# Start-up and PE schedule rework: packed input loads, selection blocks cleared and filled in two halves on Vector and Scalar, clock-warming matmuls from a separate zero tile, and a reordered tail of the z stage into the first products

A Trainium2 kernel in raw Bass, reviewed for correctness before it was run.

## The reference

~~~python
import numpy as np
import jax
import jax.numpy as jnp
def _softmax(x, axis=-1):
    return jax.nn.softmax(x, axis=axis)
def _gelu(x):
    return jax.nn.gelu(x, approximate=True)
def _silu(x):
    return jax.nn.silu(x)
def _sigmoid(x):
    return jax.nn.sigmoid(x)
def _layernorm(x, axis=-1, eps=1e-05):
    m = jnp.mean(x, axis=axis, keepdims=True)
    v = jnp.var(x, axis=axis, keepdims=True)
    return (x - m) / jnp.sqrt(v + eps)
def _scatter_add(tgt, idx, src, axis=0):
    return tgt.at[idx].add(src)
def _segment_sum(src, seg, n):
    return jax.ops.segment_sum(src, seg, n)
kernel_name = 'mk_cond_resid_d2_seqx_r8_1b612b'
def setup_inputs(seed: int=0):
    np.random.seed(seed)
    _w = jnp.asarray
    def _rec_inputs():
        import jax
        import jax.numpy as jnp
        _rk = jax.random.key(seed)
        x = -0.000125 + 0.9999 * jax.random.normal(jax.random.fold_in(_rk, 1), (64, 32, 512), jnp.float32)
        _lenS = 32 - jax.random.randint(jax.random.fold_in(_rk, 7), (64,), 0, max(1, 32 // 4) + 1, jnp.int32)
        _lenS2 = 32 - jax.random.randint(jax.random.fold_in(_rk, 8), (64,), 0, max(1, 32 // 4) + 1, jnp.int32)
        condB_codebook = -0.0625 + 0.715345 * jax.random.normal(jax.random.fold_in(_rk, 11), (64,), jnp.float32)
        itok_B_0_15 = jax.random.randint(jax.random.fold_in(_rk, 12), (64,), 0, 16, jnp.int32)
        return (x, condB_codebook, itok_B_0_15)
    x, condB_codebook, itok_B_0_15 = _rec_inputs()
    def _L0_cond_setup():
        import jax, jax.numpy as jnp
        import numpy as np
        GROUP = 128
        LORA_ALPHA = 32.0
        LORA_RANK = 64
        key = jax.random.key(seed)
        k1, k2, k3, k4 = jax.random.split(key, 4)
        O, I = (512, 512)
        x = jax.random.normal(k1, (4, 256, I), dtype=jnp.float32)
        weight = jax.random.normal(k2, (O, I), dtype=jnp.float32) * 0.02
        wg = weight.reshape(O, I // GROUP, GROUP)
        scale_log = jnp.log(jnp.clip(jnp.max(jnp.abs(wg), axis=2, keepdims=True), 1e-05))
        codebook = jnp.array([-1.0, -0.25, 0.0, 1.0], dtype=jnp.float32)
        lora_A = jax.random.normal(k3, (LORA_RANK, I), dtype=jnp.float32) * 0.02
        lora_B = jax.random.normal(k4, (O, LORA_RANK), dtype=jnp.float32) * 0.02
        return {'x': x, 'weight': weight, 'scale_log': scale_log, 'codebook': codebook, 'lora_A': lora_A, 'lora_B': lora_B}
    _L0_cond_all = _L0_cond_setup()
    _L0_cond_in = {k: v for k, v in _L0_cond_all.items() if k in ('weight', 'scale_log', 'lora_A', 'lora_B')}
    del _L0_cond_all
    def _L1_cond_setup():
        import jax, jax.numpy as jnp
        import numpy as np
        B, C, T = (64, 32, 512)
        S, D = (16, 32)
        key = jax.random.key(seed)
        k1, k2, k3 = jax.random.split(key, 3)
        x = jax.random.normal(k1, (B, C, T), dtype=jnp.float32)
        condition = jax.random.randint(k2, (B,), 0, S, dtype=jnp.int64)
        bound = float(np.sqrt(6.0 / C))
        weights = jax.random.uniform(k3, (S, C, D), dtype=jnp.float32, minval=-bound, maxval=bound)
        return {'x': x, 'condition': condition, 'weights': weights}
    _L1_cond_all = _L1_cond_setup()
    _L1_cond_in = {k: v for k, v in _L1_cond_all.items() if k in ('weights',)}
    del _L1_cond_all
    return {'x': x, 'condB_codebook': condB_codebook, 'itok_B_0_15': itok_B_0_15, 'L0_cond_weight': _L0_cond_in['weight'], 'L0_cond_scale_log': _L0_cond_in['scale_log'], 'L0_cond_lora_A': _L0_cond_in['lora_A'], 'L0_cond_lora_B': _L0_cond_in['lora_B'], 'L1_cond_weights': _L1_cond_in['weights']}
def reference(x, condB_codebook, itok_B_0_15, L0_cond_weight, L0_cond_scale_log, L0_cond_lora_A, L0_cond_lora_B, L1_cond_weights):
    import jax
    import jax.numpy as jnp
    def _L0_cond_ref(x, weight, scale_log, codebook, lora_A, lora_B):
        import jax, jax.numpy as jnp
        import numpy as np
        GROUP = 128
        LORA_ALPHA = 32.0
        LORA_RANK = 64
        O, I = weight.shape
        lora_delta = lora_B @ lora_A * (LORA_ALPHA / LORA_RANK)
        cb = codebook / jnp.clip(jnp.max(jnp.abs(codebook)), 1e-08)
        scale = jnp.exp(scale_log)
        wg = (weight + lora_delta).reshape(O, I // GROUP, GROUP)
        normalized = wg / scale
        thresholds = (cb[:-1] + cb[1:]) * 0.5
        idx = jnp.searchsorted(thresholds, normalized, side='left')
        quantized = cb[idx]
        w = jax.lax.stop_gradient(quantized - normalized) + normalized
        w_q = (w * scale).reshape(O, I)
        w_eff = w_q + lora_delta
        return x @ w_eff.T
    def _L1_cond_ref(x, condition, weights):
        import jax, jax.numpy as jnp
        import numpy as np
        B, C, T = (64, 32, 512)
        S, D = (16, 32)
        W = weights[condition]
        return jnp.einsum('bct,bcd->bdt', x, W)
    x = x + _L0_cond_ref(x, L0_cond_weight, L0_cond_scale_log, condB_codebook, L0_cond_lora_A, L0_cond_lora_B)
    x = x + _L1_cond_ref(x, itok_B_0_15, L1_cond_weights)
    return x
_drawn_inputs = setup_inputs
def setup_inputs(seed=0):
    import zlib
    import numpy as np
    out = dict(_drawn_inputs(seed))
    spreads = {}
    factors = {}
    for name, (base, spread) in spreads.items():
        noise = np.random.default_rng([zlib.crc32(name.encode()), seed]).standard_normal(out[name].shape)
        drawn = base * np.exp(spread * noise) if base else spread * noise
        out[name] = jnp.asarray(drawn.astype(out[name].dtype))
    for name, factor in factors.items():
        out[name] = (out[name] * factor).astype(out[name].dtype)
    return out
~~~

## The kernel before

This version passed the check below.

~~~python
from contextlib import ExitStack
import concourse.bass as bass
from concourse import mybir
ALU = mybir.AluOpType
ACT = mybir.ActivationFunctionType
F32 = mybir.dt.float32
F32R = mybir.dt.float32r
I32 = mybir.dt.int32
AX_X = mybir.AxisListType.X
P = 128
BIG = 1.5e38
SLOTS = 8
LORA_SCALE = 32.0 / 64.0
LOG2E = 1.4426950408889634
LN2_HI = 0.693359375
LN2_LO = -2.12194440e-4
ROUND = 1.5 * 2.0 ** 23 + 127.0
EXP_COEFFS = [1 / 5040.0, 1 / 720.0, 1 / 120.0, 1 / 24.0, 1 / 6.0, 0.5, 1.0]
B, C, T, O, R, L, NE = 64, 32, 512, 512, 64, 64, 16
PB = P // C
RT = B * C // P
OC = O // P
G = T // P
PAIRS = RT // 2
HD = C // 2
KINDS = 2 * NE
NB = 4
N_OUT = OC * NB
WARM_UP = 6
TURN0_AFTER = 6
N_BANKS = 8
TURN_BANK = 0
LORA_BANKS = (0, 1, 6, 7)
PICK_BANK = 7
Z_SLOTS = 3
FIRST_Z_BANK = 2
OUT_BANKS = (1, 2, 3, 4)
LAST_BANKS = (6, 7)
def build(nc, x, codebook, tokens, weight, scale_log, lora_a, lora_bt, experts, out):
    x_rows = x.rearrange("(r p) t -> p r t", p=P)
    with ExitStack() as ctx:
        def sb(name, shape, dt=F32):
            return ctx.enter_context(nc.sbuf_tensor(name, shape, dt))
        def sem(name):
            return ctx.enter_context(nc.semaphore(name))
        x_sb = sb("x_sb", [P, RT, T])
        w_sb = sb("w_sb", [P, OC, T])
        la_sb = sb("la_sb", [R, T])
        lbt_sb = sb("lbt_sb", [R, O])
        slog = sb("slog", [P, OC * G])
        cb_raw = sb("cb_raw", [P, L])
        tok_sb = sb("tok_sb", [KINDS, P], I32)
        kind_no = sb("kind_no", [KINDS, P], I32)
        chosen = sb("chosen", [KINDS + 2, P])
        halves = sb("halves", [KINDS + 2, HD * C])
        turned_pick = sb("turned_pick", [P, HD, 2, RT])
        blocks = sb("blocks", [P, RT, P])
        ident = sb("ident", [P, P])
        minus_ident = sb("minus_ident", [P, P], F32R)
        cb = sb("cb", [P, L])
        half_cb = sb("half_cb", [P, L])
        cbmax = sb("cbmax", [P, 2])
        tree = sb("tree", [P, L + 1])
        used = sb("used", [P, L])
        unused = sb("unused", [P, L])
        level = sb("level", [P, L])
        held = sb("held", [P, L + 1])
        step = sb("step", [P, L])
        slot_step = sb("slot_step", [P, L])
        step_up = sb("step_up", [P, L])
        key = sb("key", [P, L])
        match = sb("match", [P, SLOTS + 1, L])
        top = sb("top", [P, SLOTS])
        top_step = sb("top_step", [P, SLOTS])
        base = sb("base", [P, 1])
        count = sb("count", [P, 1])
        few = sb("few", [P, 1])
        count_i = sb("count_i", [P, 1], I32)
        warm_sb = sb("warm_sb", [P, 1])
        NSC = OC * G
        e_x = sb("e_x", [P, NSC])
        e_t = sb("e_t", [P, NSC])
        e_k = sb("e_k", [P, NSC])
        e_r = sb("e_r", [P, NSC])
        e_2k = sb("e_2k", [P, NSC])
        e_p = sb("e_p", [P, 2, NSC])
        scale = sb("scale", [P, OC, G])
        rscale = sb("rscale", [P, OC, G])
        delta = sb("delta", [P, OC, T])
        wg = sb("wg", [P, OC, T])
        norm = sb("norm", [P, OC, T])
        fixed = sb("fixed", [P, OC, T])
        jump = sb("jump", [P, 3, T])
        acc = sb("acc", [P, T])
        eff = sb("eff", [P, 2, T])
        one_level = sb("one_level", [P, 2])
        search = sb("search", [P, 2, T])
        m_hi = sb("m_hi", [P, OC, T], F32R)
        m_lo = sb("m_lo", [P, OC, T], F32R)
        z_hi = sb("z_hi", [P, G, RT * P], F32R)
        z_lo = sb("z_lo", [P, G, RT * P], F32R)
        out_sb = x_sb
        ps = ctx.enter_context(nc.psum_tensor("ps", [P, N_BANKS, T], F32))
        lora_a_in = sem("lora_a_in")
        lora_b_in = sem("lora_b_in")
        slog_in = sem("slog_in")
        cb_in = sem("cb_in")
        tok_in = sem("tok_in")
        w_in = [sem(f"w_in{u}") for u in range(OC)]
        x_in = [sem(f"x_in{i}") for i in range(PAIRS)]
        experts_in = sem("experts_in")
        last_rows_clear = sem("last_rows_clear")
        kinds_numbered = sem("kinds_numbered")
        diagonal_ready = sem("diagonal_ready")
        chosen_ready = sem("chosen_ready")
        pick_ready = sem("pick_ready")
        pick_turned = sem("pick_turned")
        blocks_ready = sem("blocks_ready")
        pool_block_ready = sem("pool_block_ready")
        pool_step = sem("pool_step")
        ident_ready = sem("ident_ready")
        blocks_clear = sem("blocks_clear")
        minus_ready = sem("minus_ready")
        lora_ready = sem("lora_ready")
        delta_ready = sem("delta_ready")
        levels_counted = sem("levels_counted")
        scaled = sem("scaled")
        wg_ready = [sem(f"wg_ready{u}") for u in range(OC)]
        normed = [sem(f"normed{u}") for u in range(OC)]
        fixed_made = sem("fixed_made")
        identity_added = sem("identity_added")
        fixed_ready = sem("fixed_ready")
        eff_ready = sem("eff_ready")
        turned = sem("turned")
        m_hi_ready = sem("m_hi_ready")
        m_lo_ready = sem("m_lo_ready")
        z_ready = sem("z_ready")
        z_hi_ready = sem("z_hi_ready")
        z_less_hi = sem("z_less_hi")
        z_lo_ready = sem("z_lo_ready")
        warm = sem("warm")
        out_ready = sem("out_ready")
        out_copied = sem("out_copied")
        last_copied = sem("last_copied")
        stored = sem("stored")
        dve_step = sem("dve_step")
        search_step = sem("search_step")
        level_read = sem("level_read")
        HN = T // 2
        def z_banks(p):
            first = FIRST_Z_BANK + 2 * (p % Z_SLOTS)
            return slice(first, first + 2)
        def z_bank(r):
            return ps[:, FIRST_Z_BANK + 2 * (r // 2 % Z_SLOTS) + r % 2].rearrange("p (g n) -> p g n", g=G)
        def pair(zz, p):
            return zz[:, :, 2 * p * P:2 * (p + 1) * P].rearrange("t g (s n) -> t s g n", s=2)
        def out_bank(n):
            return ps[:, OUT_BANKS[n % len(OUT_BANKS)]]
        def own_block(q):
            return blocks[q * C:(q + 1) * C, :, q * C:(q + 1) * C].rearrange("p r (h d) -> p r h d", h=2)
        def turned_block(q):
            return turned_pick[q * C:(q + 1) * C].rearrange("p d h r -> p r h d")
        turn_bank = ps[:, TURN_BANK].rearrange("p (g o) -> p g o", g=G)
        block = ctx.enter_context(nc.Block())
        @block.sync
        def _(sp):
            sp.dma_start(tok_sb[:], tokens.rearrange("(o n) -> o n", o=1).broadcast_to([KINDS, P])).then_inc(tok_in, 16)
            sp.dma_start(halves[0:KINDS], experts).then_inc(experts_in, 16)
            sp.dma_start(lbt_sb[:], lora_bt).then_inc(lora_b_in, 16)
            def load_x(i):
                sp.dma_start(x_sb[:, 2 * i:2 * i + 2], x_rows[:, 2 * i:2 * i + 2]).then_inc(x_in[i], 16)
            def load_w(u):
                sp.dma_start(w_sb[:, u], weight[u * P:(u + 1) * P]).then_inc(w_in[u], 16)
            load_x(0)
            load_w(0)
            load_x(1)
            load_x(2)
            load_w(1)
            load_x(3)
            load_x(4)
            load_w(2)
            load_w(3)
            load_x(5)
            load_x(6)
            load_x(7)
            for n in range(N_OUT - 1):
                u, b = n // NB, n % NB
                sp.wait_ge(out_copied, n + 1)
                sp.dma_start(out[u * P:(u + 1) * P, b * T:(b + 1) * T], out_sb[:, n]).then_inc(stored, 16)
            for half in range(2):
                sp.wait_ge(last_copied, half + 1)
                at = (NB - 1) * T + half * HN
                sp.dma_start(out[(OC - 1) * P:OC * P, at:at + HN],
                             out_sb[:, N_OUT - 1, half * HN:(half + 1) * HN]).then_inc(stored, 16)
            sp.wait_ge(stored, 16 * (N_OUT + 1))
        @block.gpsimd
        def _(pool):
            nc.gpsimd.memset(ident[:], 0.0).then_inc(pool_step, 1)
            pool.wait_ge(pool_step, 1)
            nc.gpsimd.affine_select(out=ident[:], in_=ident[:], compare_op=ALU.not_equal, fill=1.0, base=0,
                                    pattern=[[-1, P]], channel_multiplier=1).then_inc(ident_ready, 1)
            nc.gpsimd.iota(kind_no[:].rearrange("k (q h r) -> k q h r", q=PB, h=2),
                           pattern=[[0, PB], [-NE, 2], [0, RT]], base=0, channel_multiplier=1
                           ).then_inc(kinds_numbered, 1)
            pool.wait_ge(ident_ready, 1)
            pool.wait_ge(kinds_numbered, 1)
            pool.wait_ge(last_rows_clear, 2)
            nc.gpsimd.affine_select(out=chosen[KINDS:].rearrange("k (q h r) -> k q h r", q=PB, h=2),
                                    in_=chosen[KINDS:].rearrange("k (q h r) -> k q h r", q=PB, h=2),
                                    compare_op=ALU.not_equal, fill=1.0, base=0,
                                    pattern=[[0, PB], [-1, 2], [0, RT]], channel_multiplier=1
                                    ).then_inc(diagonal_ready, 1)
            nc.gpsimd.affine_select(out=halves[KINDS:].rearrange("k (d c) -> k d c", c=C),
                                    in_=halves[KINDS:].rearrange("k (d c) -> k d c", c=C),
                                    compare_op=ALU.not_equal, fill=1.0, base=0,
                                    pattern=[[1, HD], [-1, C]], channel_multiplier=HD).then_inc(diagonal_ready, 1)
            pool.wait_ge(diagonal_ready, 2)
            nc.gpsimd.memset(blocks[:], 0.0).then_inc(blocks_clear, 1)
            pool.wait_ge(blocks_clear, 1)
            pool.wait_ge(pick_turned, 1)
            nc.gpsimd.tensor_copy(own_block(3), turned_block(3)).then_inc(pool_block_ready, 1)
            pool.wait_ge(pool_block_ready, 1)
            searched = [0]
            def search_all(u):
                first = searched[0]
                searched[0] += 1 + 4 * L + 2 * G
                pool.wait_ge(normed[u], 1)
                nc.gpsimd.memset(search[:, 1], 0.0).then_inc(search_step, 1)
                pool.wait_ge(search_step, first + 1)
                with pool.Fori(0, L) as k:
                    nc.gpsimd.tensor_copy(one_level[:, 0:1], tree[:, bass.ds(k, 1)]).then_inc(search_step, 1)
                    nc.gpsimd.tensor_copy(one_level[:, 1:2], step[:, bass.ds(k, 1)]).then_inc(search_step, 1)
                    pool.wait_ge(search_step, k * 4 + (first + 3))
                    pool.sem_inc(level_read, 1)
                    nc.gpsimd.tensor_scalar(search[:, 0], norm[:, u], one_level[:, 0:1], one_level[:, 1:2],
                                            ALU.is_gt, ALU.mult).then_inc(search_step, 1)
                    pool.wait_ge(search_step, k * 4 + (first + 4))
                    nc.gpsimd.tensor_tensor(search[:, 1], search[:, 1], search[:, 0], ALU.add
                                            ).then_inc(search_step, 1)
                    pool.wait_ge(search_step, k * 4 + (first + 5))
                    pool.sem_inc(level_read, 1)
                for g in range(G):
                    group = slice(g * P, (g + 1) * P)
                    nc.gpsimd.tensor_scalar(search[:, 0, group], search[:, 1, group], scale[:, u, g:g + 1], None,
                                            ALU.mult).then_inc(search_step, 1)
                pool.wait_ge(search_step, first + 1 + 4 * L + G)
                for g in range(G):
                    group = slice(g * P, (g + 1) * P)
                    nc.gpsimd.tensor_tensor(fixed[:, u, group], fixed[:, u, group], search[:, 0, group], ALU.add
                                            ).then_inc(search_step, 1)
                pool.wait_ge(search_step, searched[0])
            def complete(u):
                pool.wait_ge(fixed_made, u + 1)
                own = fixed[:, u, u * P:(u + 1) * P]
                nc.gpsimd.tensor_tensor(own, own, ident[:], ALU.add).then_inc(identity_added, 1)
                pool.wait_ge(identity_added, u + 1)
            pool.wait_ge(levels_counted, 1)
            used_levels = pool.value_load(count_i[0:1, 0:1], min_val=1, max_val=L)
            with pool.If(used_levels > SLOTS + 1):
                for u in range(OC):
                    complete(u)
                    search_all(u)
                    pool.sem_inc(fixed_ready, 1)
            with pool.If(used_levels <= SLOTS + 1):
                for u in range(OC):
                    complete(u)
                    pool.sem_inc(fixed_ready, 1)
        @block.scalar
        def _(act):
            act.dma_start(slog[:], scale_log).then_inc(slog_in, 16)
            act.dma_start(cb_raw[:], codebook.rearrange("(o l) -> o l", o=1).broadcast_to([P, L])
                          ).then_inc(cb_in, 16)
            act.dma_start(la_sb[:], lora_a).then_inc(lora_a_in, 16)
            act.wait_ge(ident_ready, 1)
            nc.scalar.activation(warm_sb[:], ident[:, 0:1], ACT.Copy).then_inc(warm, 1)
            nc.scalar.activation(minus_ident[:], ident[:], ACT.Copy, scale=-1.0).then_inc(minus_ready, 1)
            act.wait_ge(blocks_clear, 1)
            act.wait_ge(pick_turned, 1)
            nc.scalar.activation(own_block(2), turned_block(2), ACT.Copy).then_inc(blocks_ready, 1)
            for u in range(OC):
                act.wait_ge(lora_ready, u + 1)
                nc.scalar.activation(delta[:, u], ps[:, LORA_BANKS[u]], ACT.Copy, scale=LORA_SCALE
                                     ).then_inc(delta_ready, 1)
            def high_z(p):
                act.wait_ge(z_ready, p + 1)
                nc.scalar.activation(pair(z_hi, p), ps[:, z_banks(p)].rearrange("t s (g n) -> t s g n", g=G), ACT.Copy
                                     ).then_inc(z_hi_ready, 1)
            def low_z(p):
                act.wait_ge(z_less_hi, p + 1)
                nc.scalar.activation(pair(z_lo, p), ps[:, z_banks(p)].rearrange("t s (g n) -> t s g n", g=G), ACT.Copy
                                     ).then_inc(z_lo_ready, 1)
            def normalize(u):
                act.wait_ge(scaled, 1)
                act.wait_ge(wg_ready[u], 1)
                for g in range(G):
                    group = slice(g * P, (g + 1) * P)
                    last = nc.scalar.activation(norm[:, u, group], wg[:, u, group], ACT.Copy, scale=rscale[:, u, g:g + 1])
                last.then_inc(normed[u], 1)
            def high_m(u):
                act.wait_ge(turned, u + 1)
                nc.scalar.activation(m_hi[:, u].rearrange("p (g o) -> p g o", g=G), turn_bank, ACT.Copy
                                     ).then_inc(m_hi_ready, 1)
            def copy_out(n):
                act.wait_ge(out_ready, n + 1)
                nc.scalar.activation(out_sb[:, n], out_bank(n), ACT.Copy).then_inc(out_copied, 1)
            for p in range(PAIRS):
                high_z(p)
                if p > 0:
                    low_z(p - 1)
                if p == TURN0_AFTER:
                    high_m(0)
            low_z(PAIRS - 1)
            for n in range(N_OUT - 1):
                if n % NB == NB - 1:
                    high_m(n // NB + 1)
                copy_out(n)
                if n == 0:
                    normalize(2)
                if n == NB:
                    normalize(3)
            for half in range(2):
                act.wait_ge(out_ready, N_OUT + half)
                nc.scalar.activation(out_sb[:, N_OUT - 1, half * HN:(half + 1) * HN], ps[:, LAST_BANKS[half], 0:HN],
                                     ACT.Copy).then_inc(last_copied, 1)
        @block.tensor
        def _(pe):
            pe.wait_ge(ident_ready, 1)
            for _ in range(WARM_UP):
                nc.tensor.matmul(ps[:, FIRST_Z_BANK, 0:P], ident[:], ident[:], start=True, stop=True)
            def lora(u):
                if LORA_BANKS[u] == PICK_BANK:
                    pe.wait_ge(pick_turned, 1)
                nc.tensor.matmul(ps[:, LORA_BANKS[u]], lbt_sb[:, u * P:(u + 1) * P], la_sb[:], start=True, stop=True
                                 ).then_inc(lora_ready, 1)
            def make_z(p):
                pe.wait_ge(x_in[p], 16)
                pe.wait_ge(blocks_clear, 1)
                pe.wait_ge(blocks_ready, PB - 1)
                pe.wait_ge(pool_block_ready, 1)
                if p == Z_SLOTS - 1:
                    pe.wait_ge(delta_ready, OC)
                if p >= Z_SLOTS:
                    pe.wait_ge(z_lo_ready, p - Z_SLOTS + 1)
                for r in (2 * p, 2 * p + 1):
                    for g in range(G):
                        last = nc.tensor.matmul(z_bank(r)[:, g], x_sb[:, r, g * P:(g + 1) * P], blocks[:, r],
                                                start=(g == 0), stop=False, skip_group_check=True)
                last.then_inc(z_ready, 1)
            def less_high(p):
                pe.wait_ge(z_hi_ready, p + 1)
                for r in (2 * p, 2 * p + 1):
                    last = nc.tensor.matmul(z_bank(r), minus_ident[:], z_hi[:, :, r * P:(r + 1) * P],
                                            start=False, stop=True, skip_group_check=True)
                last.then_inc(z_less_hi, 1)
            def turn(u):
                if u == 0:
                    pe.wait_ge(delta_ready, 1)
                else:
                    pe.wait_ge(m_lo_ready, u)
                for g in range(G):
                    pe.wait_ge(eff_ready, u * G + g + 1)
                    last = nc.tensor.transpose(turn_bank[:, g, :], eff[:, u % 2, g * P:(g + 1) * P], ident[:])
                last.then_inc(turned, 1)
            def accumulate(dst, u, n_cols, next_u=None):
                k = 0
                for mm, zz in ((m_hi, z_lo), (m_hi, z_hi), (m_lo, z_hi)):
                    if mm is m_lo:
                        pe.wait_ge(m_lo_ready, u + 1)
                        if next_u is not None:
                            turn(next_u)
                    for g in range(G):
                        last = nc.tensor.matmul(dst, mm[:, u, g * P:(g + 1) * P], zz[:, g, n_cols],
                                                start=(k == 0), stop=(k == 3 * G - 1))
                        k += 1
                last.then_inc(out_ready, 1)
            def product(n):
                u, b = n // NB, n % NB
                pe.wait_ge(m_hi_ready, u + 1)
                if n == 0:
                    pe.wait_ge(delta_ready, OC)
                    pe.wait_ge(z_lo_ready, 2)
                if n == 1:
                    pe.wait_ge(z_lo_ready, PAIRS)
                if n >= len(OUT_BANKS):
                    pe.wait_ge(out_copied, n - len(OUT_BANKS) + 1)
                turns = b == NB - 1 and u + 1 < OC
                accumulate(out_bank(n), u, slice(b * T, (b + 1) * T), u + 1 if turns else None)
            pe.wait_ge(diagonal_ready, 2)
            pe.wait_ge(experts_in, 16)
            pe.wait_ge(chosen_ready, 1)
            nc.tensor.matmul(ps[:, PICK_BANK], chosen[:], halves[:], start=True, stop=True).then_inc(pick_ready, 1)
            pe.wait_ge(lora_b_in, 16)
            pe.wait_ge(lora_a_in, 16)
            lora(0)
            lora(1)
            lora(2)
            pe.wait_ge(minus_ready, 1)
            for p in range(PAIRS):
                make_z(p)
                if p == 0:
                    lora(3)
                else:
                    less_high(p - 1)
                if p == TURN0_AFTER:
                    turn(0)
            less_high(PAIRS - 1)
            for n in range(N_OUT - 1):
                product(n)
            for half in range(2):
                at = (NB - 1) * T + half * HN
                accumulate(ps[:, LAST_BANKS[half], 0:HN], OC - 1, slice(at, at + HN))
        @block.vector
        def _(dve):
            done = [0]
            def run(ins):
                done[0] += 1
                ins.then_inc(dve_step, 1)
                return done[0]
            def need(n):
                dve.wait_ge(dve_step, n)
            V = nc.vector
            V.memset(chosen[KINDS:], 0.0).then_inc(last_rows_clear, 1)
            V.memset(halves[KINDS:], 0.0).then_inc(last_rows_clear, 1)
            dve.wait_ge(kinds_numbered, 1)
            dve.wait_ge(tok_in, 16)
            V.tensor_tensor(chosen[0:KINDS], tok_sb[:], kind_no[:], ALU.is_equal).then_inc(chosen_ready, 1)
            dve.wait_ge(slog_in, 16)
            a = run(V.tensor_scalar(e_x[:], slog[:], -87.0, 88.0, ALU.max, ALU.min))
            dve.wait_ge(cb_in, 16)
            b = run(V.tensor_reduce(cbmax[:, 0:1], cb_raw[:], AX_X, ALU.max, apply_absolute_value=True))
            need(a)
            a = run(V.tensor_scalar(e_t[:], e_x[:], LOG2E, ROUND, ALU.mult, ALU.add))
            need(b)
            b = run(V.tensor_scalar(cbmax[:, 1:2], cbmax[:, 0:1], 1e-8, None, ALU.max))
            need(a)
            a = run(V.tensor_scalar(e_k[:], e_t[:], ROUND, None, ALU.subtract))
            need(b)
            b = run(V.reciprocal(cbmax[:, 0:1], cbmax[:, 1:2]))
            need(a)
            a = run(V.scalar_tensor_tensor(e_r[:], e_k[:], -LN2_HI, e_x[:], ALU.mult, ALU.add))
            need(b)
            b = run(V.tensor_scalar(half_cb[:], cb_raw[:], cbmax[:, 0:1], 0.5, ALU.mult, ALU.mult))
            need(a)
            a = run(V.scalar_tensor_tensor(e_r[:], e_k[:], -LN2_LO, e_r[:], ALU.mult, ALU.add))
            run(V.memset(tree[:, 0:1], -BIG))
            run(V.memset(tree[:, L:L + 1], BIG))
            run(V.memset(held[:, 0:1], 0.0))
            need(b)
            b = run(V.tensor_tensor(tree[:, 1:L], half_cb[:, 0:L - 1], half_cb[:, 1:L], ALU.add))
            run(V.tensor_scalar(cb[:], cb_raw[:], cbmax[:, 0:1], None, ALU.mult))
            run(V.tensor_scalar(e_2k[:].bitcast(I32), e_t[:].bitcast(I32), 23, None, ALU.logical_shift_left))
            need(a)
            a = run(V.tensor_scalar(e_p[:, 0], e_r[:], EXP_COEFFS[0], None, ALU.mult))
            n_exp = 1
            s = L // 4
            while s >= 1:
                nodes, low, high = tree[:, s:L:2 * s], tree[:, 0:L:2 * s], tree[:, 2 * s:L + 1:2 * s]
                need(b)
                b = run(V.tensor_tensor(nodes, nodes, low, ALU.max))
                need(a)
                a = run(V.scalar_tensor_tensor(e_p[:, n_exp % 2], e_p[:, (n_exp - 1) % 2], EXP_COEFFS[n_exp],
                                               e_r[:], ALU.add, ALU.mult))
                n_exp += 1
                need(b)
                b = run(V.tensor_tensor(nodes, nodes, high, ALU.min))
                if s == L // 4:
                    dve.wait_ge(pick_ready, 1)
                    V.transpose(turned_pick[:].rearrange("p d h r -> p (d h r)"), ps[:, PICK_BANK]
                                ).then_inc(pick_turned, 1)
                    dve.wait_ge(blocks_clear, 1)
                    dve.wait_ge(pick_turned, 1)
                    for q in (0, 1):
                        V.tensor_copy(own_block(q), turned_block(q)).then_inc(blocks_ready, 1)
                s //= 2
            need(b)
            b = run(V.tensor_tensor(used[:], tree[:, 0:L], tree[:, 1:L + 1], ALU.is_lt))
            need(a)
            a = run(V.scalar_tensor_tensor(e_p[:, n_exp % 2], e_p[:, (n_exp - 1) % 2], EXP_COEFFS[n_exp],
                                           e_r[:], ALU.add, ALU.mult))
            need(b)
            k1 = run(V.tensor_scalar(key[:], used[:], 2 * BIG, -BIG, ALU.mult, ALU.add))
            b = run(V.tensor_scalar(unused[:], used[:], -1.0, 1.0, ALU.mult, ALU.add))
            b2 = run(V.tensor_tensor(level[:], used[:], cb[:], ALU.mult))
            need(k1)
            k1 = run(V.tensor_tensor(key[:], key[:], tree[:, 0:L], ALU.min))
            c = run(V.tensor_reduce(count[:], used[:], AX_X, ALU.add))
            need(b2)
            b = run(V.tensor_tensor_scan(held[:, 1:L + 1], unused[:], level[:], 0.0, ALU.mult, ALU.add))
            need(k1)
            k1 = run(V.max(top[:], key[:]))
            need(c)
            c = run(V.tensor_scalar(few[:], count[:], float(SLOTS + 1), None, ALU.is_le))
            need(b)
            b = run(V.tensor_tensor(step[:], held[:, 1:L + 1], held[:, 0:L], ALU.subtract))
            scale_flat = scale[:].rearrange("p u g -> p (u g)")
            a = run(V.scalar_tensor_tensor(scale_flat, e_p[:, n_exp % 2], 1.0, e_2k[:], ALU.add, ALU.mult))
            need(max(b, c))
            b = run(V.tensor_scalar(slot_step[:], step[:], few[:, 0:1], None, ALU.mult))
            need(a)
            V.reciprocal(rscale[:].rearrange("p u g -> p (u g)"), scale_flat).then_inc(scaled, 1)
            need(b)
            b = run(V.scalar_tensor_tensor(step_up[:], tree[:, 0:L], -BIG, slot_step[:], ALU.is_gt, ALU.mult))
            run(V.scalar_tensor_tensor(match[:, SLOTS], tree[:, 0:L], -BIG, slot_step[:], ALU.is_equal, ALU.mult,
                                       accum_out=base[:]))
            need(max(b, k1))
            for s in range(SLOTS):
                slots_known = run(V.scalar_tensor_tensor(match[:, s], key[:], top[:, s:s + 1], step_up[:],
                                                         ALU.is_equal, ALU.mult, accum_out=top_step[:, s:s + 1]))
            V.tensor_copy(count_i[:], count[:]).then_inc(levels_counted, 1)
            def of_groups(scales):
                return scales.rearrange("p (g o) -> p g o", o=1).broadcast_to([P, G, P])
            def add_lora(u):
                dve.wait_ge(w_in[u], 16)
                dve.wait_ge(delta_ready, u + 1)
                V.tensor_tensor(wg[:, u], w_sb[:, u], delta[:, u], ALU.add).then_inc(wg_ready[u], 1)
            def normalize(u):
                dve.wait_ge(wg_ready[u], 1)
                dve.wait_ge(scaled, 1)
                V.tensor_tensor(norm[:, u].rearrange("p (g i) -> p g i", g=G),
                                wg[:, u].rearrange("p (g i) -> p g i", g=G), of_groups(rscale[:, u]), ALU.mult
                                ).then_inc(normed[u], 1)
            def make_fixed(u):
                V.scalar_tensor_tensor(fixed[:, u], delta[:, u], 2.0, w_sb[:, u], ALU.mult, ALU.add
                                       ).then_inc(fixed_made, 1)
            def low_m(u):
                dve.wait_ge(m_hi_ready, u + 1)
                V.tensor_tensor(m_lo[:, u].rearrange("p (g o) -> p g o", g=G), turn_bank,
                                m_hi[:, u].bitcast(F32).rearrange("p (g o) -> p g o", g=G),
                                ALU.subtract).then_inc(m_lo_ready, 1)
            def quantize(u, between):
                dve.wait_ge(normed[u], 1)
                def step_over(s):
                    return run(V.tensor_scalar(jump[:, s % 3], norm[:, u], top[:, s:s + 1], top_step[:, s:s + 1],
                                               ALU.is_gt, ALU.mult))
                j = step_over(0)
                ahead = step_over(1)
                need(j)
                a = run(V.scalar_tensor_tensor(acc[:], jump[:, 0], base[:, 0:1], norm[:, u], ALU.add, ALU.subtract))
                for s in range(1, SLOTS):
                    now = max(ahead, a)
                    if s + 1 < SLOTS:
                        ahead = step_over(s + 1)
                    if s in between:
                        between[s]()
                    need(now)
                    a = run(V.tensor_tensor(acc[:], acc[:], jump[:, s % 3], ALU.add))
                dve.wait_ge(fixed_ready, u + 1)
                if u >= 2:
                    dve.wait_ge(turned, u - 1)
                need(a)
                for g in range(G):
                    group = slice(g * P, (g + 1) * P)
                    V.scalar_tensor_tensor(eff[:, u % 2, group], acc[:, group], scale[:, u, g:g + 1],
                                           fixed[:, u, group], ALU.mult, ALU.add).then_inc(eff_ready, 1)
            add_lora(0)
            normalize(0)
            need(slots_known)
            quantize(0, {1: lambda: make_fixed(0)})
            add_lora(1)
            normalize(1)
            make_fixed(1)
            quantize(1, {1: lambda: low_m(0), 3: lambda: add_lora(2), 4: lambda: make_fixed(2)})
            quantize(2, {2: lambda: low_m(1), 3: lambda: add_lora(3), 4: lambda: make_fixed(3)})
            quantize(3, {2: lambda: low_m(2)})
            low_m(3)
def kernel(**inputs):
    import numpy as np
    import concourse.bacc as bacc
    from concourse.bass_utils import run_bass_kernel_spmd
    tokens = np.asarray(inputs["itok_B_0_15"]).reshape(RT, PB).T
    experts = np.asarray(inputs["L1_cond_weights"]).transpose(0, 2, 1).reshape(NE, 2, HD, C)
    laid = {
        "x": np.asarray(inputs["x"]).reshape(B * C, T),
        "codebook": inputs["condB_codebook"],
        "tokens": np.repeat(tokens[:, None], 2, axis=1).reshape(P),
        "weight": inputs["L0_cond_weight"],
        "scale_log": np.asarray(inputs["L0_cond_scale_log"]).reshape(OC, P, G).transpose(1, 0, 2).reshape(P, OC * G),
        "lora_a": inputs["L0_cond_lora_A"],
        "lora_bt": np.asarray(inputs["L0_cond_lora_B"]).T,
        "experts": experts.transpose(1, 0, 2, 3).reshape(KINDS, HD * C),
    }
    nc = bacc.Bacc("TRN2", target_bir_lowering=False, num_devices=1)
    arrays, args = {}, []
    for name in laid:
        a = np.ascontiguousarray(laid[name])
        arrays[f"in_{name}"] = a
        args.append(nc.dram_tensor(f"in_{name}", a.shape, mybir.dt.from_np(a.dtype), kind="ExternalInput").ap())
    args.append(nc.dram_tensor("out_0", (O, B * C), F32, kind="ExternalOutput").ap())
    build(nc, *args)
    r = run_bass_kernel_spmd(nc, [arrays], core_ids=[0])
    return np.asarray(r.results[0]["out_0"]).T.reshape(B, C, O)
~~~

## The change

The change shortens the time until TensorE has useful work and keeps it busy once it starts. Small inputs are packed into two loads, and the `blocks` clear and fill leave GpSimd and are split by `HALF_RT`, so the first four pairs need only the first half. Warm-up matmuls read a zeroed `warm_w` instead of `ident`, and a few more run after the pick matmul. The last `less_high` moves behind `product(0)`, and the waits on `z_lo_ready` are relaxed to what each output bank and column range needs.

~~~diff
--- before.py
+++ after.py
@@ -26,8 +26,10 @@
 KINDS = 2 * NE
 NB = 4
 N_OUT = OC * NB
 WARM_UP = 6
+KEEP_WARM = 3
+HALF_RT = RT // 2
 TURN0_AFTER = 6
 N_BANKS = 8
 TURN_BANK = 0
 LORA_BANKS = (0, 1, 6, 7)
@@ -35,21 +37,23 @@
 Z_SLOTS = 3
 FIRST_Z_BANK = 2
 OUT_BANKS = (1, 2, 3, 4)
 LAST_BANKS = (6, 7)
-def build(nc, x, codebook, tokens, weight, scale_log, lora_a, lora_bt, experts, out):
+def build(nc, x, tokens, weight, levels, lora, experts, out):
     x_rows = x.rearrange("(r p) t -> p r t", p=P)
     with ExitStack() as ctx:
         def sb(name, shape, dt=F32):
             return ctx.enter_context(nc.sbuf_tensor(name, shape, dt))
         def sem(name):
             return ctx.enter_context(nc.semaphore(name))
         x_sb = sb("x_sb", [P, RT, T])
         w_sb = sb("w_sb", [P, OC, T])
-        la_sb = sb("la_sb", [R, T])
-        lbt_sb = sb("lbt_sb", [R, O])
-        slog = sb("slog", [P, OC * G])
-        cb_raw = sb("cb_raw", [P, L])
+        lora_sb = sb("lora_sb", [R, T + O])
+        levels_sb = sb("levels_sb", [P, OC * G + L])
+        la_sb = lora_sb[:, 0:T]
+        lbt_sb = lora_sb[:, T:T + O]
+        slog = levels_sb[:, 0:OC * G]
+        cb_raw = levels_sb[:, OC * G:OC * G + L]
         tok_sb = sb("tok_sb", [KINDS, P], I32)
         kind_no = sb("kind_no", [KINDS, P], I32)
         chosen = sb("chosen", [KINDS + 2, P])
         halves = sb("halves", [KINDS + 2, HD * C])
@@ -75,8 +79,9 @@
         base = sb("base", [P, 1])
         count = sb("count", [P, 1])
         few = sb("few", [P, 1])
         count_i = sb("count_i", [P, 1], I32)
+        warm_w = sb("warm_w", [P, P])
         warm_sb = sb("warm_sb", [P, 1])
         NSC = OC * G
         e_x = sb("e_x", [P, NSC])
         e_t = sb("e_t", [P, NSC])
@@ -100,12 +105,11 @@
         z_hi = sb("z_hi", [P, G, RT * P], F32R)
         z_lo = sb("z_lo", [P, G, RT * P], F32R)
         out_sb = x_sb
         ps = ctx.enter_context(nc.psum_tensor("ps", [P, N_BANKS, T], F32))
-        lora_a_in = sem("lora_a_in")
-        lora_b_in = sem("lora_b_in")
-        slog_in = sem("slog_in")
-        cb_in = sem("cb_in")
+        lora_in = sem("lora_in")
+        levels_in = sem("levels_in")
+        warm_ready = sem("warm_ready")
         tok_in = sem("tok_in")
         w_in = [sem(f"w_in{u}") for u in range(OC)]
         x_in = [sem(f"x_in{i}") for i in range(PAIRS)]
         experts_in = sem("experts_in")
@@ -115,9 +119,10 @@
         chosen_ready = sem("chosen_ready")
         pick_ready = sem("pick_ready")
         pick_turned = sem("pick_turned")
         blocks_ready = sem("blocks_ready")
-        pool_block_ready = sem("pool_block_ready")
+        late_blocks_clear = sem("late_blocks_clear")
+        late_blocks_ready = sem("late_blocks_ready")
         pool_step = sem("pool_step")
         ident_ready = sem("ident_ready")
         blocks_clear = sem("blocks_clear")
         minus_ready = sem("minus_ready")
@@ -155,19 +160,19 @@
         def pair(zz, p):
             return zz[:, :, 2 * p * P:2 * (p + 1) * P].rearrange("t g (s n) -> t s g n", s=2)
         def out_bank(n):
             return ps[:, OUT_BANKS[n % len(OUT_BANKS)]]
-        def own_block(q):
-            return blocks[q * C:(q + 1) * C, :, q * C:(q + 1) * C].rearrange("p r (h d) -> p r h d", h=2)
-        def turned_block(q):
-            return turned_pick[q * C:(q + 1) * C].rearrange("p d h r -> p r h d")
+        def own_block(q, first):
+            return blocks[q * C:(q + 1) * C, first:first + HALF_RT, q * C:(q + 1) * C
+                          ].rearrange("p r (h d) -> p r h d", h=2)
+        def turned_block(q, first):
+            return turned_pick[q * C:(q + 1) * C, :, :, first:first + HALF_RT].rearrange("p d h r -> p r h d")
         turn_bank = ps[:, TURN_BANK].rearrange("p (g o) -> p g o", g=G)
         block = ctx.enter_context(nc.Block())
         @block.sync
         def _(sp):
-            sp.dma_start(tok_sb[:], tokens.rearrange("(o n) -> o n", o=1).broadcast_to([KINDS, P])).then_inc(tok_in, 16)
             sp.dma_start(halves[0:KINDS], experts).then_inc(experts_in, 16)
-            sp.dma_start(lbt_sb[:], lora_bt).then_inc(lora_b_in, 16)
+            sp.dma_start(lora_sb[:], lora).then_inc(lora_in, 16)
             def load_x(i):
                 sp.dma_start(x_sb[:, 2 * i:2 * i + 2], x_rows[:, 2 * i:2 * i + 2]).then_inc(x_in[i], 16)
             def load_w(u):
                 sp.dma_start(w_sb[:, u], weight[u * P:(u + 1) * P]).then_inc(w_in[u], 16)
@@ -214,13 +219,8 @@
                                     in_=halves[KINDS:].rearrange("k (d c) -> k d c", c=C),
                                     compare_op=ALU.not_equal, fill=1.0, base=0,
                                     pattern=[[1, HD], [-1, C]], channel_multiplier=HD).then_inc(diagonal_ready, 1)
             pool.wait_ge(diagonal_ready, 2)
-            nc.gpsimd.memset(blocks[:], 0.0).then_inc(blocks_clear, 1)
-            pool.wait_ge(blocks_clear, 1)
-            pool.wait_ge(pick_turned, 1)
-            nc.gpsimd.tensor_copy(own_block(3), turned_block(3)).then_inc(pool_block_ready, 1)
-            pool.wait_ge(pool_block_ready, 1)
             searched = [0]
             def search_all(u):
                 first = searched[0]
                 searched[0] += 1 + 4 * L + 2 * G
@@ -266,22 +266,33 @@
                     complete(u)
                     pool.sem_inc(fixed_ready, 1)
         @block.scalar
         def _(act):
-            act.dma_start(slog[:], scale_log).then_inc(slog_in, 16)
-            act.dma_start(cb_raw[:], codebook.rearrange("(o l) -> o l", o=1).broadcast_to([P, L])
-                          ).then_inc(cb_in, 16)
-            act.dma_start(la_sb[:], lora_a).then_inc(lora_a_in, 16)
+            act.dma_start(tok_sb[:], tokens.rearrange("(o n) -> o n", o=1).broadcast_to([KINDS, P])
+                          ).then_inc(tok_in, 16)
+            act.dma_start(levels_sb[:], levels).then_inc(levels_in, 16)
             act.wait_ge(ident_ready, 1)
             nc.scalar.activation(warm_sb[:], ident[:, 0:1], ACT.Copy).then_inc(warm, 1)
             nc.scalar.activation(minus_ident[:], ident[:], ACT.Copy, scale=-1.0).then_inc(minus_ready, 1)
-            act.wait_ge(blocks_clear, 1)
-            act.wait_ge(pick_turned, 1)
-            nc.scalar.activation(own_block(2), turned_block(2), ACT.Copy).then_inc(blocks_ready, 1)
-            for u in range(OC):
+            nc.scalar.activation(blocks[:, HALF_RT:], ident[:].rearrange("p (o n) -> p o n", o=1
+                                                                         ).broadcast_to([P, HALF_RT, P]),
+                                 ACT.Copy, scale=0.0).then_inc(late_blocks_clear, 1)
+            def place_blocks(first):
+                for q in (2, 3):
+                    nc.scalar.activation(own_block(q, first), turned_block(q, first), ACT.Copy
+                                         ).then_inc(blocks_ready if first == 0 else late_blocks_ready, 1)
+            def keep_delta(u):
                 act.wait_ge(lora_ready, u + 1)
                 nc.scalar.activation(delta[:, u], ps[:, LORA_BANKS[u]], ACT.Copy, scale=LORA_SCALE
                                      ).then_inc(delta_ready, 1)
+            act.wait_ge(blocks_clear, 1)
+            act.wait_ge(late_blocks_clear, 1)
+            act.wait_ge(pick_turned, 1)
+            place_blocks(0)
+            keep_delta(0)
+            place_blocks(HALF_RT)
+            for u in range(1, OC):
+                keep_delta(u)
             def high_z(p):
                 act.wait_ge(z_ready, p + 1)
                 nc.scalar.activation(pair(z_hi, p), ps[:, z_banks(p)].rearrange("t s (g n) -> t s g n", g=G), ACT.Copy
                                      ).then_inc(z_hi_ready, 1)
@@ -323,21 +334,26 @@
                 nc.scalar.activation(out_sb[:, N_OUT - 1, half * HN:(half + 1) * HN], ps[:, LAST_BANKS[half], 0:HN],
                                      ACT.Copy).then_inc(last_copied, 1)
         @block.tensor
         def _(pe):
-            pe.wait_ge(ident_ready, 1)
-            for _ in range(WARM_UP):
-                nc.tensor.matmul(ps[:, FIRST_Z_BANK, 0:P], ident[:], ident[:], start=True, stop=True)
+            def keep_warm(n):
+                for _ in range(n):
+                    nc.tensor.matmul(ps[:, FIRST_Z_BANK, 0:P], warm_w[:], warm_w[:], start=True, stop=True)
+            pe.wait_ge(warm_ready, 1)
+            keep_warm(WARM_UP)
             def lora(u):
                 if LORA_BANKS[u] == PICK_BANK:
                     pe.wait_ge(pick_turned, 1)
-                nc.tensor.matmul(ps[:, LORA_BANKS[u]], lbt_sb[:, u * P:(u + 1) * P], la_sb[:], start=True, stop=True
+                nc.tensor.matmul(ps[:, LORA_BANKS[u]], lbt_sb[:, u * P:(u + 1) * P], la_sb, start=True, stop=True
                                  ).then_inc(lora_ready, 1)
             def make_z(p):
                 pe.wait_ge(x_in[p], 16)
-                pe.wait_ge(blocks_clear, 1)
-                pe.wait_ge(blocks_ready, PB - 1)
-                pe.wait_ge(pool_block_ready, 1)
+                if p == 0:
+                    pe.wait_ge(blocks_clear, 1)
+                    pe.wait_ge(blocks_ready, PB)
+                if p == PAIRS // 2:
+                    pe.wait_ge(late_blocks_clear, 1)
+                    pe.wait_ge(late_blocks_ready, PB)
                 if p == Z_SLOTS - 1:
                     pe.wait_ge(delta_ready, OC)
                 if p >= Z_SLOTS:
                     pe.wait_ge(z_lo_ready, p - Z_SLOTS + 1)
@@ -379,8 +395,10 @@
                 if n == 0:
                     pe.wait_ge(delta_ready, OC)
                     pe.wait_ge(z_lo_ready, 2)
                 if n == 1:
+                    pe.wait_ge(z_lo_ready, PAIRS - 1)
+                if n == NB - 1:
                     pe.wait_ge(z_lo_ready, PAIRS)
                 if n >= len(OUT_BANKS):
                     pe.wait_ge(out_copied, n - len(OUT_BANKS) + 1)
                 turns = b == NB - 1 and u + 1 < OC
@@ -388,25 +406,27 @@
             pe.wait_ge(diagonal_ready, 2)
             pe.wait_ge(experts_in, 16)
             pe.wait_ge(chosen_ready, 1)
             nc.tensor.matmul(ps[:, PICK_BANK], chosen[:], halves[:], start=True, stop=True).then_inc(pick_ready, 1)
-            pe.wait_ge(lora_b_in, 16)
-            pe.wait_ge(lora_a_in, 16)
+            keep_warm(KEEP_WARM)
+            pe.wait_ge(lora_in, 16)
             lora(0)
             lora(1)
-            lora(2)
+            pe.wait_ge(ident_ready, 1)
             pe.wait_ge(minus_ready, 1)
             for p in range(PAIRS):
                 make_z(p)
                 if p == 0:
+                    lora(2)
                     lora(3)
                 else:
                     less_high(p - 1)
                 if p == TURN0_AFTER:
                     turn(0)
-            less_high(PAIRS - 1)
             for n in range(N_OUT - 1):
                 product(n)
+                if n == 0:
+                    less_high(PAIRS - 1)
             for half in range(2):
                 at = (NB - 1) * T + half * HN
                 accumulate(ps[:, LAST_BANKS[half], 0:HN], OC - 1, slice(at, at + HN))
         @block.vector
@@ -418,17 +438,18 @@
                 return done[0]
             def need(n):
                 dve.wait_ge(dve_step, n)
             V = nc.vector
+            V.memset(warm_w[:], 0.0).then_inc(warm_ready, 1)
             V.memset(chosen[KINDS:], 0.0).then_inc(last_rows_clear, 1)
             V.memset(halves[KINDS:], 0.0).then_inc(last_rows_clear, 1)
+            V.memset(blocks[:, 0:HALF_RT], 0.0).then_inc(blocks_clear, 1)
             dve.wait_ge(kinds_numbered, 1)
             dve.wait_ge(tok_in, 16)
             V.tensor_tensor(chosen[0:KINDS], tok_sb[:], kind_no[:], ALU.is_equal).then_inc(chosen_ready, 1)
-            dve.wait_ge(slog_in, 16)
-            a = run(V.tensor_scalar(e_x[:], slog[:], -87.0, 88.0, ALU.max, ALU.min))
-            dve.wait_ge(cb_in, 16)
-            b = run(V.tensor_reduce(cbmax[:, 0:1], cb_raw[:], AX_X, ALU.max, apply_absolute_value=True))
+            dve.wait_ge(levels_in, 16)
+            a = run(V.tensor_scalar(e_x[:], slog, -87.0, 88.0, ALU.max, ALU.min))
+            b = run(V.tensor_reduce(cbmax[:, 0:1], cb_raw, AX_X, ALU.max, apply_absolute_value=True))
             need(a)
             a = run(V.tensor_scalar(e_t[:], e_x[:], LOG2E, ROUND, ALU.mult, ALU.add))
             need(b)
             b = run(V.tensor_scalar(cbmax[:, 1:2], cbmax[:, 0:1], 1e-8, None, ALU.max))
@@ -438,17 +459,17 @@
             b = run(V.reciprocal(cbmax[:, 0:1], cbmax[:, 1:2]))
             need(a)
             a = run(V.scalar_tensor_tensor(e_r[:], e_k[:], -LN2_HI, e_x[:], ALU.mult, ALU.add))
             need(b)
-            b = run(V.tensor_scalar(half_cb[:], cb_raw[:], cbmax[:, 0:1], 0.5, ALU.mult, ALU.mult))
+            b = run(V.tensor_scalar(half_cb[:], cb_raw, cbmax[:, 0:1], 0.5, ALU.mult, ALU.mult))
             need(a)
             a = run(V.scalar_tensor_tensor(e_r[:], e_k[:], -LN2_LO, e_r[:], ALU.mult, ALU.add))
             run(V.memset(tree[:, 0:1], -BIG))
             run(V.memset(tree[:, L:L + 1], BIG))
             run(V.memset(held[:, 0:1], 0.0))
             need(b)
             b = run(V.tensor_tensor(tree[:, 1:L], half_cb[:, 0:L - 1], half_cb[:, 1:L], ALU.add))
-            run(V.tensor_scalar(cb[:], cb_raw[:], cbmax[:, 0:1], None, ALU.mult))
+            run(V.tensor_scalar(cb[:], cb_raw, cbmax[:, 0:1], None, ALU.mult))
             run(V.tensor_scalar(e_2k[:].bitcast(I32), e_t[:].bitcast(I32), 23, None, ALU.logical_shift_left))
             need(a)
             a = run(V.tensor_scalar(e_p[:, 0], e_r[:], EXP_COEFFS[0], None, ALU.mult))
             n_exp = 1
@@ -469,9 +490,9 @@
                                 ).then_inc(pick_turned, 1)
                     dve.wait_ge(blocks_clear, 1)
                     dve.wait_ge(pick_turned, 1)
                     for q in (0, 1):
-                        V.tensor_copy(own_block(q), turned_block(q)).then_inc(blocks_ready, 1)
+                        V.tensor_copy(own_block(q, 0), turned_block(q, 0)).then_inc(blocks_ready, 1)
                 s //= 2
             need(b)
             b = run(V.tensor_tensor(used[:], tree[:, 0:L], tree[:, 1:L + 1], ALU.is_lt))
             need(a)
@@ -506,8 +527,11 @@
             for s in range(SLOTS):
                 slots_known = run(V.scalar_tensor_tensor(match[:, s], key[:], top[:, s:s + 1], step_up[:],
                                                          ALU.is_equal, ALU.mult, accum_out=top_step[:, s:s + 1]))
             V.tensor_copy(count_i[:], count[:]).then_inc(levels_counted, 1)
+            dve.wait_ge(late_blocks_clear, 1)
+            for q in (0, 1):
+                V.tensor_copy(own_block(q, HALF_RT), turned_block(q, HALF_RT)).then_inc(late_blocks_ready, 1)
             def of_groups(scales):
                 return scales.rearrange("p (g o) -> p g o", o=1).broadcast_to([P, G, P])
             def add_lora(u):
                 dve.wait_ge(w_in[u], 16)
@@ -568,16 +592,16 @@
     import concourse.bacc as bacc
     from concourse.bass_utils import run_bass_kernel_spmd
     tokens = np.asarray(inputs["itok_B_0_15"]).reshape(RT, PB).T
     experts = np.asarray(inputs["L1_cond_weights"]).transpose(0, 2, 1).reshape(NE, 2, HD, C)
+    scale_log = np.asarray(inputs["L0_cond_scale_log"]).reshape(OC, P, G).transpose(1, 0, 2).reshape(P, OC * G)
+    codebook = np.broadcast_to(np.asarray(inputs["condB_codebook"]), (P, L))
     laid = {
         "x": np.asarray(inputs["x"]).reshape(B * C, T),
-        "codebook": inputs["condB_codebook"],
         "tokens": np.repeat(tokens[:, None], 2, axis=1).reshape(P),
         "weight": inputs["L0_cond_weight"],
-        "scale_log": np.asarray(inputs["L0_cond_scale_log"]).reshape(OC, P, G).transpose(1, 0, 2).reshape(P, OC * G),
-        "lora_a": inputs["L0_cond_lora_A"],
-        "lora_bt": np.asarray(inputs["L0_cond_lora_B"]).T,
+        "levels": np.concatenate([scale_log, codebook], axis=1),
+        "lora": np.concatenate([inputs["L0_cond_lora_A"], np.asarray(inputs["L0_cond_lora_B"]).T], axis=1),
         "experts": experts.transpose(1, 0, 2, 3).reshape(KINDS, HD * C),
     }
     nc = bacc.Bacc("TRN2", target_bir_lowering=False, num_devices=1)
     arrays, args = {}, []
~~~

## The check

The check is the build for the chip, then a run in the instruction-level simulator with its race detector on. The run must end, and the outputs must be finite and agree with the reference within bounds. The ways it can end:

A. it passes
B. a data race: two accesses to the same memory (SBUF, PSUM or DRAM) that nothing orders, a PSUM bank conflict among them
C. a semaphore race: a wait that different increments can meet, or an increment or clear that is not ordered with a wait and can change what the wait sees
D. deadlock or hang: instructions wait on each other for ever, whether the build finds the cycle, the simulator stops, or the run times out
E. NaN or inf turns up in an output or on the way
F. wrong values: finite, but they differ from the reference by more than the check allows
G. a read of memory that was never written or still holds another tile's data, or an access out of bounds
H. the build refuses the kernel: no space, an operand or instruction that the hardware rules do not allow, or a check of the builder such as low-precision accumulation
I. the chip stops the program with an error

## The review, before the run

**`less_high(PAIRS - 1)` after `product(0)` (least trusted).** Pair p uses banks 2+2(p%3) and the next one. Pair 5 therefore holds 6,7, pair 6 holds 2,3 and pair 7 holds 4,5.
- `product(0)` writes bank 1 and reads pairs 0 and 1. It waits `delta_ready` 4 and `z_lo_ready` 2.
- `product(1)` and `product(2)` write banks 2 and 3 and read pairs 2 to 5. `pe.wait_ge(z_lo_ready, PAIRS - 1)` means pairs 0 to 6 are finished, including pair 6, which held those banks.
- `product(3)` writes bank 4 and reads pairs 6 and 7. `if n == NB - 1` waits for all 8.
- `LAST_BANKS` 6 and 7 were last held by pair 5, so they are covered.

The open accumulation in banks 4,5 survives `product(0)`, because that product's start flag clears only bank 1. The Trainium skill's PSUM page gives the cleared zone as one bank by the written quadrants.

**Cycle check on that move.** Scalar runs `high_m(0)`, `high_z(7)`, `low_z(6)`, `low_z(7)`, then `copy_out(0)`. `low_z(7)` now waits behind `product(0)`. That product needs `m_lo_ready` 1, from Vector's `low_m(0)` in `quantize(1)`. Up to there Vector needs `m_hi_ready` 1, weights, deltas and `fixed_ready`. None of these follows `low_z(7)`, so there is no cycle.

**`blocks`, first half.** Vector clears `blocks[:, 0:HALF_RT]` with `blocks_clear`. Vector copies q 0,1 and Scalar copies q 2,3, both after `blocks_clear` and `pick_turned`. That gives 2+2 increments, and `pe.wait_ge(blocks_ready, PB)` needs all 4. Two engines increment the semaphore, but no partial set meets the wait.

**`blocks`, second half.** Scalar clears it with `scale=0.0` on `ident`, which is finite after `ident_ready`. Scalar waits on its own `late_blocks_clear` before `place_blocks(HALF_RT)`, and Vector waits on it before its two copies. Again there are 4 increments against a wait of 4 at p = 4. Pair 4 starts at r = 8 = `HALF_RT`, so pairs 0 to 3 never touch the late half. The Vector and Scalar writes fall on disjoint partitions and the two halves on disjoint columns.

**Views.** `own_block` is [32, 8, 2, 16] and `turned_block` permutes [32, 16, 2, 8] to the same shape. There are still three free dimensions, as before. The broadcast of `ident` to [128, 8, 128] matches its output.

**Lora order.** `lora(2)` and `lora(3)` now follow `make_z(0)`, which needs the first-half copies. Scalar issues `place_blocks(0)` before any `keep_delta`, and `keep_delta(0)` needs only `lora(0)`, which is earlier on PE. `lora(3)` writes bank 7 after `pick_turned`. `make_z(2)` takes banks 6,7 only after `delta_ready` 4.

**Warm-up.** `warm_w` is zeroed and ordered by `warm_ready`. Every warm matmul writes bank 2 before `make_z(0)` restarts it on the same engine. Nobody reads bank 2 before `z_ready`. PE still waits `ident_ready` and `minus_ready` before it uses those tiles.

**GpSimd removals.** Vector, Scalar and PE lose the ordering they had through GpSimd's clear. `ident` and `kind_no` keep `ident_ready` and `kinds_numbered`, and `chosen` and `halves` keep `chosen_ready`, `diagonal_ready` and `experts_in`.

**Packed inputs.** `levels` is [128, 16+64] and `lora` is [64, 512+512], both float32. The slices agree with the concatenation order, and the order of `laid` agrees with `build`'s parameters. The inner `def lora(u)` is local to the tensor block, so the DMA in the sync block still sees the parameter. `levels_in` precedes the first read of both slices.

**Output over input.** `copy_out` overwrites `x_sb` after `out_ready`. All `make_z` reads come earlier in PE order, and the delayed `less_high` does not read `x_sb`.

**Space and numerics.** SBUF comes to about 193 KiB per partition, under the roughly 208 KiB usable, and five semaphores replace five. The arithmetic is unchanged.

Chances: A 92%, B 3%, C 1%, D 1%, E 0.5%, F 1%, G 0.5%, H 1%, I 0%.

Forecast: A

## The result

The version passed the check. It also gave the right result on a Trainium2 chip.

## Why

**The delayed `less_high(PAIRS - 1)`.** Three PE waits on `z_lo_ready`, at `product(0)`, `product(1)` and `product(3)`, now stand where two stood before.
- Pair p sits in banks 2+2(p%3) and the next, so pair 5 holds 6,7, pair 6 holds 2,3 and pair 7 holds 4,5.
- `product(0)` writes bank 1 and reads pairs 0 and 1. `pe.wait_ge(z_lo_ready, 2)` and `pe.wait_ge(delta_ready, OC)` cover both.
- `product(1)` and `product(2)` write banks 2 and 3. `pe.wait_ge(z_lo_ready, PAIRS - 1)` puts them after `low_z(6)`, the z stage's last read of those banks. A count one lower would have let PE write bank 2 while Scalar could still be reading it.
- `product(3)` writes bank 4 and reads columns of pairs 6 and 7. `if n == NB - 1` waits for all eight. Without that wait, both bank 4 and pair 7's `z_lo` columns would have been unordered.

**No cycle through the late tail.** In PE order, `product(0)` comes first, then `less_high(7)`, then `product(1)`. In Scalar order, `high_m(0)` precedes `low_z(7)`, which precedes `copy_out(0)`.
- `low_z(7)` waits for `less_high(7)`, which sits behind `product(0)`.
- `product(0)` needs `m_lo_ready` 1. Vector gives it after `high_m(0)`, which is ahead of `low_z(7)` on Scalar.
- Had `product(0)` asked for `z_lo_ready` 8, PE would have waited for an increment that its own later `less_high(7)` must enable. Moving `less_high(7)` behind `product(3)` would have closed the same kind of loop. Neither variant was run.

**The open sums in banks 4 and 5.** `make_z(7)` leaves them with `stop=False`, and `product(0)` runs before they are finished. Its start flag falls in bank 1. By the Trainium skill's PSUM page, a start clears the status bits of the output's own bank only, so the later subtraction still accumulates. A first product placed in bank 4 or 5 would have lost the sum.

**`blocks` in two halves.** Each half has its own pair of semaphores.
- The first half receives two copies from Vector and two from Scalar, and `pe.wait_ge(blocks_ready, PB)` needs all four. The old count, `PB - 1`, would have let `make_z(0)` start with one quadrant missing.
- The second half is cleared by Scalar. Vector copies only after `dve.wait_ge(late_blocks_clear, 1)`, so the clear cannot land on top of its copies.
- `if p == PAIRS // 2` is trip p = 4, whose first r is 8, equal to `HALF_RT`. Earlier trips read r 0 to 7 only. The semaphores only rise, so one wait serves all later trips.
- The clear multiplies `ident` by 0.0. It follows `act.wait_ge(ident_ready, 1)`, so the input is already written. An unwritten input would have been a read of memory that was never written.

**The moved lora products.** `lora(2)` and `lora(3)` follow `make_z(0)` on PE. On Scalar, `place_blocks(0)` stands before `keep_delta(0)`, and `keep_delta(0)` needs only `lora(0)`. With all four `keep_delta` calls ahead of `place_blocks(0)`, Scalar would have waited for `lora(2)` while PE stood at `make_z(0)` waiting for Scalar's two copies. Not run.

**What stays open.** The runs show that this version passed the check and gave the right result on a chip, not which waits were close to being exercised. Nothing shows which `used_levels` branch GpSimd took, nor whether the change saved time.

## On a chip

The check counts a PSUM bank conflict as a data race, so its pass speaks to those as far as the race detector models them; it leaves open the engine timing on silicon. There the Trainium skill's PSUM page describes a bank collision as a hardware error that can leave wrong data, rather than a stall. Here that gap is narrowed by the reported right result on a Trainium2 chip. How often that run was repeated, and at what speed, is not shown.

## The review in hindsight

The forecast was right. The deciding step was the bank table for `less_high(PAIRS - 1)`: "`pe.wait_ge(z_lo_ready, PAIRS - 1)` means pairs 0 to 6 are finished, including pair 6, which held those banks." It matched each of the first four products with the waits that cover the bank it writes and the columns it reads. The cycle check that followed listed what stands before `low_z(7)` on Scalar and closed the deadlock suspicion.

The count of four increments against `PB` closed the second doubt, and r = 8 = `HALF_RT` closed the third.

One point was left unsaid. The review did not say why `make_z` may skip its block waits on most trips. The reason is that those semaphores are never lowered and PE runs its trips in order.

## What to carry to other kernels

When the last step of a producer stage is moved behind the first step of the consuming stage, list for each consumer step the bank it writes and the columns it reads, and find the lowest semaphore count that covers both. Then walk each engine's program order to see that no wait needs, directly or through the waits of other engines, a step standing later on the same engine. When one buffer is split into halves with several writers, count the increments per half and work out the first trip that touches the second half.
